# A change to a kernel

A Trainium2 kernel in Tile for eight cores. Each change is traced through the code before it is run; then its result is given, and at the end why.

## The inputs

From the reference program:

~~~python
kernel_name = 'mk_seq_preln_d1_jaxref_r4_ef20d3'
~~~

The reference program's inputs, by name, type and shape, before any split over the cores:

~~~text
L0_attn_x: bfloat16 [8, 1024, 256]
L0_attn_in_proj_w: bfloat16 [1024, 256]
L0_attn_conv_w: bfloat16 [512, 1, 4]
L0_attn_x_proj_w: bfloat16 [96, 512]
L0_attn_dt_proj_w: bfloat16 [512, 64]
L0_attn_dt_proj_b: bfloat16 [512]
L0_attn_A_log: bfloat16 [512, 16]
L0_attn_D: bfloat16 [512]
L0_attn_out_proj_w: bfloat16 [256, 512]
L0_ffn_Ws1: bfloat16 [256, 128]
L0_ffn_Ws2: bfloat16 [128, 256]
L0_ffn_W1: bfloat16 [8, 256, 128]
L0_ffn_W2: bfloat16 [8, 128, 256]
L0_ffn_Wr: bfloat16 [256, 8]
~~~

## The kernel

This version passes the check below.

~~~python
import concourse.bass as bass
from concourse import mybir
from concourse.libnrt import PhysicalAddress, get_dma_mask_from_physical, logical_to_physical_core_id
from concourse.masks import make_identity
BF = mybir.dt.bfloat16
F32 = mybir.dt.float32
AF = mybir.ActivationFunctionType
OP = mybir.AluOpType
CHUNKS = [256, 512, 256]
L, DM, ED, NS, R, K, NE, FF = 1024, 256, 512, 16, 64, 4, 8, 128
NI = ED // 128
GROUPS = [list(range(8))]
def input_shard_spec():
    return {"L0_attn_x": (("core_a", "core_b", "hbm"), None, None)}
def kernel(tc, ins, outs):
    nc = tc.nc
    out = outs[0]
    PS = bass.MemoryType.PSUM
    with (
        tc.tile_pool(name="const", bufs=1) as cp,
        tc.tile_pool(name="pre", bufs=2) as pp,
        tc.tile_pool(name="scan", bufs=4) as sp,
        tc.tile_pool(name="post", bufs=2) as qp,
        tc.tile_pool(name="dram", bufs=2, space=bass.MemoryType.DRAM) as dp,
        tc.tile_pool(name="psb", bufs=2, space=PS) as psb,
        tc.tile_pool(name="psy", bufs=1, space=PS) as psy,
        tc.tile_pool(name="psw", bufs=3, space=PS) as psw,
    ):
        x = ins["L0_attn_x"]
        xs = cp.tile([128, 8, DM], BF, name="xs")
        def load_x(c):
            nc.sync.dma_start(
                out=xs[:, 2 * c : 2 * c + 2, :],
                in_=x[0, 256 * c : 256 * c + 256, :].rearrange("(j p) d -> p j d", p=128),
            )
        win = cp.tile([128, 2, NI, DM], BF, name="win")
        wsrc = ins["L0_attn_in_proj_w"].rearrange("(h p i) d -> p h i d", h=2, p=128)
        convw = cp.tile([128, NI, K], BF, name="convw")
        xw = cp.tile([96, ED], BF, name="xw")
        dtw = cp.tile([128, NI, R], BF, name="dtw")
        alog = cp.tile([128, NI, NS], BF, name="alog")
        dtb_b = cp.tile([128, NI], BF, name="dtb_b")
        dsk = cp.tile([128, NI], BF, name="dsk")
        wo = cp.tile([128, 2, ED], BF, name="wo")
        w1 = cp.tile([128, 2, NE + 1, FF], BF, name="w1")
        w2 = cp.tile([128, NE + 1, DM], BF, name="w2")
        wr = cp.tile([128, 2, NE], BF, name="wr")
        ident = cp.tile([128, 128], BF, name="ident")
        mhalf = cp.tile([128, 1], F32, name="mhalf")
        sel = cp.tile([NE, NE, 128], BF, name="sel")
        wk = cp.tile([128, 2, K, NI, 128], BF, name="wk")
        wz = cp.tile([128, 2, NI, 128], BF, name="wz")
        xwT = cp.tile([128, NI, 96], BF, name="xwT")
        dtwT = cp.tile([R, NI, 128], BF, name="dtwT")
        aneg = cp.tile([128, NI, NS], F32, name="aneg")
        dtb = cp.tile([128, NI], F32, name="dtb")
        diagD = cp.tile([128, NI, 128], BF, name="diagD")
        xnT = cp.tile([128, 2, 3 + L], BF, name="xnT")
        hlast = cp.tile([128, NI, NS], BF, name="hlast")
        woT = cp.tile([128, NI, DM], BF, name="woT")
        def ln_stats(src, NT, pool, tag):
            st = pool.tile([128, NT, nc.vector.BN_STATS_DIM], F32, name="st" + tag)
            mv = pool.tile([128, NT, 2], F32, name="mv" + tag)
            for j in range(NT):
                nc.vector.bn_stats(st[:, j, :], src[:, j, :])
                nc.vector.bn_aggr(mv[:, j, :], st[:, j, :])
            rs = pool.tile([128, NT], F32, name="rs" + tag)
            nc.vector.tensor_scalar_add(rs[:], mv[:, :, 1], 1.0e-5)
            nc.gpsimd.tensor_tensor(out=rs[:], in0=rs[:], in1=mhalf[:].to_broadcast([128, NT]), op=OP.pow)
            return mv, rs
        def ln_apply(src, NT, dst, mv, rs):
            for j in range(NT):
                nc.vector.tensor_scalar(
                    out=dst[:, j, :], in0=src[:, j, :], scalar1=mv[:, j, 0:1], scalar2=rs[:, j : j + 1],
                    op0=OP.subtract, op1=OP.mult,
                )
        def norm_transpose(xn, NT):
            ps = psw.tile([128, 2, NT * 128], BF, name="w")
            for a in range(2):
                for j in range(NT):
                    nc.tensor.transpose(ps[:, a, j * 128 : j * 128 + 128], xn[:, j, a * 128 : a * 128 + 128], ident[:])
            return ps
        def diag_vector(dst, src, n):
            nc.vector.tensor_tensor(
                out=dst, in0=ident[:].unsqueeze(1).to_broadcast([128, n, 128]),
                in1=src.unsqueeze(2).to_broadcast([128, n, 128]), op=OP.mult,
            )
        def diag_pool(dst, src, n):
            nc.gpsimd.affine_select(
                dst, src.unsqueeze(2).to_broadcast([128, n, 128]),
                pattern=[[0, n], [1, 128]], compare_op=OP.is_equal, fill=0.0, base=0, channel_multiplier=-1,
            )
        def silu2(dst, ps):
            th = pp.tile([128, ps.shape[1]], F32, name="th")
            nc.scalar.activation(th[:], ps[:], AF.Tanh, scale=0.5)
            nc.vector.scalar_tensor_tensor(out=dst, in0=th[:], scalar=1.0, in1=ps[:], op0=OP.add, op1=OP.mult)
        def conv(s, i):
            t0, T = s["t0"], s["T"]
            ps = psw.tile([128, T], F32, name="w")
            for q in range(2 * K):
                a, k = q // K, q % K
                nc.tensor.matmul(
                    ps[:], lhsT=wk[:, a, k, i, :], rhs=xnT[:, a, t0 + k : t0 + k + T],
                    start=(q == 0), stop=(q == 2 * K - 1),
                )
            return ps
        def zproj(s, i):
            t0, T = s["t0"], s["T"]
            ps = psw.tile([128, T], F32, name="w")
            for a in range(2):
                nc.tensor.matmul(ps[:], lhsT=wz[:, a, i, :], rhs=xnT[:, a, 3 + t0 : 3 + t0 + T], start=(a == 0), stop=(a == 1))
            return ps
        def xproj(s):
            T, NT, xc = s["T"], s["NT"], s["xc"]
            pd = psw.tile([96, T], F32, name="w")
            for i in range(NI):
                nc.tensor.matmul(pd[:], lhsT=xwT[:, i, :], rhs=xc[:, i, :], start=(i == 0), stop=(i == NI - 1))
            pb = psw.tile([128, NT, NS], F32, name="w")
            for j in range(NT):
                for i in range(NI):
                    nc.tensor.matmul(
                        pb[:, j, :], lhsT=xc[:, i, j * 128 : j * 128 + 128], rhs=xwT[:, i, R : R + NS],
                        start=(i == 0), stop=(i == NI - 1),
                    )
            return pd, pb
        def c_rows(s, dbc):
            T = s["T"]
            cdr = dp.tile([NS, T], BF, name="cdr")
            nc.sync.dma_start(out=cdr[:], in_=dbc[80:96, :])
            cbc = s["cbc"] = pp.tile([128, NS, T], BF, name="cbc", tag=f"cbc{T}", bufs=1)
            nc.sync.dma_start(out=cbc[:], in_=cdr[:].flatten().partition_broadcast(128))
        def soft(s, i, dbc):
            pt = psw.tile([128, s["T"]], F32, name="w")
            nc.tensor.matmul(pt[:], lhsT=dtwT[:, i, :], rhs=dbc[0:R, :], start=True, stop=True)
            nc.scalar.activation(s["delta"][:, i, :], pt[:], AF.Softplus, bias=dtb[:, i : i + 1])
        def dx_transpose(s, j, dx):
            px = psw.tile([128, NI, 128], BF, name="w")
            for i in range(NI):
                nc.tensor.transpose(px[:, i, :], dx[:, i, j * 128 : j * 128 + 128], ident[:])
            return px
        def tiles(s):
            T, NT = s["T"], s["T"] // 128
            s["NT"], s["j0"] = NT, s["t0"] // 128
            s["xc"] = pp.tile([128, NI, T], BF, name="xc", tag=f"xc{T}", bufs=1)
            s["delta"] = pp.tile([128, NI, T], F32, name="delta", tag=f"delta{T}", bufs=1)
            s["diagb"] = pp.tile([128, NT, NS, 128], BF, name="diagb", tag=f"diagb{T}", bufs=1)
            s["dxT"] = pp.tile([128, NT, NI, 128], BF, name="dxT", tag=f"dxT{T}", bufs=1)
            s["a0"] = None
        def spin(n):
            t = psy.tile([128, 128], F32, name="y")
            for _ in range(n):
                nc.tensor.matmul(t[:], lhsT=ident[:], rhs=ident[:], start=True, stop=True)
        def startup(s, nxt):
            T, NT = s["T"], s["T"] // 128
            load_x(0)
            nc.scalar.dma_start(out=win[:, 0], in_=wsrc[:, 0])
            nc.sync.dma_start(out=convw[:], in_=ins["L0_attn_conv_w"].rearrange("(p i) o k -> p i (o k)", p=128))
            nc.vector.memset(mhalf[:], -0.5)
            warm = pp.tile([128, 1], F32, name="warm")
            nc.scalar.activation(warm[:], mhalf[:], AF.Exp)
            make_identity(nc, ident[:])
            spin(30)
            nc.scalar.dma_start(out=win[:, 1], in_=wsrc[:, 1])
            nc.sync.dma_start(out=xw[:], in_=ins["L0_attn_x_proj_w"][:, :])
            nc.sync.dma_start(out=dtw[:], in_=ins["L0_attn_dt_proj_w"].rearrange("(p i) r -> p i r", p=128))
            load_x(1)
            load_x(2)
            nc.vector.memset(xnT[:, :, 0:3], 0.0)
            dg = [pp.tile([128, K, 128], BF, name="dg", bufs=4) for i in range(NI)]
            st0 = ln_stats(xs[:, 0:NT, :], NT, pp, "")
            diag_vector(dg[0][:], convw[:, 0, :], K)
            diag_vector(dg[1][:], convw[:, 1, :], K)
            diag_pool(dg[2][:], convw[:, 2, :], K)
            diag_pool(dg[3][:], convw[:, 3, :], K)
            nc.gpsimd.dma_start(out=alog[:], in_=ins["L0_attn_A_log"].rearrange("(p i) n -> p i n", p=128))
            nc.gpsimd.dma_start(out=dtb_b[:], in_=ins["L0_attn_dt_proj_b"].rearrange("(p i) -> p i", p=128))
            nc.gpsimd.dma_start(out=dsk[:], in_=ins["L0_attn_D"].rearrange("(p i) -> p i", p=128))
            xn = pp.tile([128, NT, DM], BF, name="xn")
            ln_apply(xs[:, 0:NT, :], NT, xn, *st0)
            def taps(i, ps):
                for a in range(2):
                    nc.tensor.matmul(ps[a], lhsT=win[:, 0, i, a * 128 : a * 128 + 128], rhs=dg[i][:], start=True, stop=True)
            def taps_out(i, ps):
                (nc.scalar.copy if i == 0 else nc.vector.tensor_copy)(wk[:, 0, :, i, :], ps[0])
                nc.scalar.copy(wk[:, 1, :, i, :], ps[1])
            def big():
                t = psb.tile([128, 2, K, 128], F32, name="b")
                return [t[:, 0], t[:, 1]]
            pt = [big(), big()]
            taps(0, pt[0])
            taps(1, pt[1])
            taps_out(0, pt[0])
            px = norm_transpose(xn, NT)
            pt.append([psw.tile([128, K, 128], F32, name="w")[:] for _ in range(2)])
            taps(2, pt[2])
            taps_out(1, pt[1])
            nc.vector.tensor_copy(xnT[:, :, 3 : 3 + T], px[:])
            pt.append(big())
            taps(3, pt[3])
            taps_out(2, pt[2])
            taps_out(3, pt[3])
            pc = [conv(s, 0)]
            px = psw.tile([128, NI, 96], BF, name="w")
            for i in range(NI):
                nc.tensor.transpose(px[:, i, :], xw[:, i::NI], ident[0:96, 0:96])
            nc.vector.tensor_scalar_mul(xwT[:], px[:], 0.5)
            pc.append(conv(s, 1))
            silu2(s["xc"][:, 0, :], pc[0])
            px = psw.tile([R, NI, 128], BF, name="w")
            for i in range(NI):
                nc.tensor.transpose(px[:, i, :], dtw[:, i, :], ident[:])
            nc.vector.tensor_copy(dtwT[:], px[:])
            pc.append(conv(s, 2))
            silu2(s["xc"][:, 1, :], pc[1])
            pc.append(conv(s, 3))
            silu2(s["xc"][:, 2, :], pc[2])
            silu2(s["xc"][:, 3, :], pc[3])
            nc.vector.tensor_copy(dtb[:], dtb_b[:])
            pz = psb.tile([128, 2, NI, 128], F32, name="b")
            for a in range(2):
                for i in range(NI):
                    nc.tensor.matmul(pz[:, a, i, :], lhsT=win[:, 1, i, a * 128 : a * 128 + 128], rhs=ident[:], start=True, stop=True)
            pd, pb = xproj(s)
            nc.scalar.activation(aneg[:], alog[:], AF.Exp)
            dbc = pp.tile([96, T], BF, name="dbc")
            nc.vector.tensor_copy(dbc[:], pd[:])
            bt = pp.tile([128, NT, NS], BF, name="bt")
            nc.vector.tensor_copy(bt[:], pb[:])
            c_rows(s, dbc)
            for i in range(NI):
                soft(s, i, dbc)
            spin(20)
            nc.vector.tensor_scalar_mul(aneg[:], aneg[:], -1.0)
            diagb, dxT, delta = s["diagb"], s["dxT"], s["delta"]
            diag_vector(diagb[:, 1, 0:4, :], bt[:, 1, 0:4], 4)
            for n in (0, 4):
                diag_pool(diagb[:, 0, n : n + 4, :], bt[:, 0, n : n + 4], 4)
            dx = pp.tile([128, NI, T], BF, name="dx", bufs=1)
            for i in range(NI):
                nc.vector.tensor_tensor(out=dx[:, i, :], in0=delta[:, i, :], in1=s["xc"][:, i, :], op=OP.mult)
            nc.vector.memset(delta[:, :, 0:1], 1.0e30)
            for j in range(NT):
                px = dx_transpose(s, j, dx)
                nc.vector.tensor_copy(dxT[:, j], px[:])
            s["ready"] = True
            diag_vector(diagb[:, 1, 4:8, :], bt[:, 1, 4:8], 4)
            diag_pool(diagb[:, 0, 8:16, :], bt[:, 0, 8:16], 8)
            diag_pool(diagb[:, 1, 8:16, :], bt[:, 1, 8:16], 8)
            unit_decay(units[0])
            unit_input(units[0])
            for a in range(2):
                nc.scalar.copy(wz[:, a], pz[:, a])
            unit_decay(units[1])
            spin(16)
            nxt["stats"] = ln_stats(xs[:, 2:4, :], 2, pp, "")
        def rest_loads():
            load_x(3)
            nc.sync.dma_start(out=wo[:], in_=ins["L0_attn_out_proj_w"].rearrange("(a p) e -> p a e", p=128))
            w1src = ins["L0_ffn_W1"].rearrange("e (a p) f -> p a e f", p=128)
            for a in range(2):
                nc.sync.dma_start(out=w1[:, a, 0:NE, :], in_=w1src[:, a])
            nc.sync.dma_start(out=w1[:, :, NE, :], in_=ins["L0_ffn_Ws1"].rearrange("(a p) f -> p a f", p=128))
            nc.sync.dma_start(out=w2[:, 0:NE, :], in_=ins["L0_ffn_W2"].rearrange("e f d -> f e d"))
            nc.sync.dma_start(out=w2[:, NE, :], in_=ins["L0_ffn_Ws2"][:, :])
            nc.sync.dma_start(out=wr[:], in_=ins["L0_ffn_Wr"].rearrange("(a p) e -> p a e", p=128))
        def later_weights():
            ps = psw.tile([128, NI, DM], BF, name="w")
            for i in range(NI):
                for a in range(2):
                    nc.tensor.transpose(ps[:, i, a * 128 : a * 128 + 128], wo[:, a, i::NI], ident[:])
            yield
            nc.scalar.activation(woT[:], ps[:], AF.Copy, scale=0.25)
            nc.gpsimd.tensor_copy(sel[:], ident[0:NE, 0:NE].unsqueeze(2).to_broadcast([NE, NE, 128]))
            yield
        def norm1(t0, st=None):
            j0 = t0 // 128
            xn = pp.tile([128, 2, DM], BF, name="xn")
            if st is None:
                st = ln_stats(xs[:, j0 : j0 + 2, :], 2, pp, "")
                yield
            ln_apply(xs[:, j0 : j0 + 2, :], 2, xn, *st)
            yield
            ps = norm_transpose(xn, 2)
            yield
            nc.scalar.copy(xnT[:, :, 3 + t0 : 3 + t0 + 256], ps[:])
        def pre(s):
            T = s["T"]
            tiles(s)
            NT, xc, delta, dxT, diagb = s["NT"], s["xc"], s["delta"], s["dxT"], s["diagb"]
            ps = None
            for i in range(NI):
                if ps is not None:
                    silu2(xc[:, i - 1, :], ps)
                ps = conv(s, i)
                yield
            silu2(xc[:, NI - 1, :], ps)
            yield
            pd, pb = xproj(s)
            yield
            dbc = pp.tile([96, T], BF, name="dbc")
            nc.scalar.copy(dbc[:], pd[:])
            bt = pp.tile([128, NT, NS], BF, name="bt")
            nc.scalar.copy(bt[:], pb[:])
            c_rows(s, dbc)
            HN = NS // 2
            for j in range(NT):
                if j % 4 == 1:
                    btf = pp.tile([128, NS], F32, name="btf")
                    nc.vector.tensor_copy(btf[:], pb[:, j, :])
                    for n in range(NS):
                        nc.vector.tensor_scalar_mul(diagb[:, j, n, :], ident[:], btf[:, n : n + 1])
                elif j % 4 == 3:
                    btf = pp.tile([128, NS], F32, name="btf")
                    nc.vector.tensor_copy(btf[:], pb[:, j, :])
                    s["diag_act"] = (j, btf)
                else:
                    for nh in range(2):
                        n = slice(nh * HN, nh * HN + HN)
                        diag_pool(diagb[:, j, n, :], bt[:, j, n], HN)
            yield
            dx = pp.tile([128, NI, T], BF, name="dx", bufs=1)
            for i in range(NI):
                soft(s, i, dbc)
                nc.gpsimd.tensor_tensor(out=dx[:, i, :], in0=delta[:, i, :], in1=xc[:, i, :], op=OP.mult)
            dfirst = pp.tile([128, NI], F32, name="dfirst")
            nc.scalar.copy(dfirst[:], delta[:, :, 0])
            yield
            nc.gpsimd.memset(delta[:, :, 0:1], 1.0e30)
            a0 = pp.tile([128, NI, NS], F32, name="a0")
            for i in range(NI):
                nc.scalar.activation(a0[:, i, :], aneg[:, i, :], AF.Exp, scale=dfirst[:, i : i + 1])
            yield
            for j in range(0, NT, 2):
                px = [dx_transpose(s, j + q, dx) for q in range(2)]
                yield
                for q in range(2):
                    nc.scalar.copy(dxT[:, j + q], px[q][:])
                if j + 3 == NT - 1:
                    q, btf = s["diag_act"]
                    for n in range(NS):
                        nc.scalar.activation(diagb[:, q, n, :], ident[:], AF.Copy, scale=btf[:, n : n + 1])
            s["a0"] = a0
            s["ready"] = True
            yield
        def gate(s):
            T = s["T"]
            zs = s["zs"] = pp.tile([128, NI, T], BF, name="zs", tag=f"zs{T}", bufs=1)
            ps = None
            for i in range(NI + 1):
                if ps is not None:
                    silu2(zs[:, i - 1, :], ps)
                if i < NI:
                    ps = zproj(s, i)
                yield
        def unit_decay(u):
            s, i, g = u["s"], u["i"], u["g"]
            T, NG = s["T"], 1024 // s["T"]
            a = u["a"] = sp.tile([128, NG, T], F32, name="a")
            for n in range(NG):
                nc.scalar.activation(a[:, n, :], s["delta"][:, i, :], AF.Exp, scale=aneg[:, i, g * NG + n : g * NG + n + 1])
        def unit_input(u):
            s, i, g = u["s"], u["i"], u["g"]
            T, NT, NG = s["T"], s["NT"], 1024 // s["T"]
            carries = s["a0"] is not None
            if carries and g == 0:
                cy = s["cy"] = sp.tile([128, NS], BF, name="cy")
                nc.gpsimd.tensor_tensor(out=cy[:], in0=s["a0"][:, i, :], in1=hlast[:, i, :], op=OP.mult)
            b = u["b"] = psb.tile([128, NG, T], F32, name="b")
            NB = 512 // T
            for bk in range(NG // NB):
                ns = slice(bk * NB, bk * NB + NB)
                nn = slice(g * NG + bk * NB, g * NG + bk * NB + NB)
                for j in range(NT):
                    nc.tensor.matmul(
                        b[:, ns, j * 128 : j * 128 + 128], lhsT=s["dxT"][:, j, i, :], rhs=s["diagb"][:, j, nn, :],
                        start=(j == 0), stop=(j == NT - 1) and not carries, skip_group_check=True,
                    )
                if carries:
                    nc.tensor.matmul(b[:, ns, 0], lhsT=ident[:], rhs=s["cy"][:, nn], start=False, stop=True, skip_group_check=True)
        def unit_scan(u):
            s, i, g = u["s"], u["i"], u["g"]
            T, NG = s["T"], 1024 // s["T"]
            n0 = g * NG
            h = sp.tile([128, NG, T], BF, name="h", bufs=3)
            nc.vector.tensor_tensor_scan(
                out=h[:].rearrange("p n t -> p (n t)"), data0=u["a"][:].rearrange("p n t -> p (n t)"),
                data1=u["b"][:].rearrange("p n t -> p (n t)"), initial=0.0, op0=OP.mult, op1=OP.add,
            )
            hc = u["hc"] = sp.tile([128, NG, T], BF, name="hc", bufs=5)
            eng = nc.vector if u["k"] + 1 == len(units) else nc.gpsimd
            eng.tensor_tensor(out=hc[:], in0=h[:], in1=s["cbc"][:, n0 : n0 + NG, :], op=OP.mult)
            if s["c"] + 1 < nch:
                nc.gpsimd.tensor_copy(hlast[:, i, n0 : n0 + NG], h[:, :, T - 1])
        def unit_sum(u):
            s, i, g = u["s"], u["i"], u["g"]
            T, NG = s["T"], 1024 // s["T"]
            n0 = g * NG
            if g == 0:
                s["y"] = psy.tile([128, T], F32, name="y")
                nc.tensor.matmul(s["y"][:], lhsT=diagD[:, i, :], rhs=s["xc"][:, i, :], start=True, stop=False)
            y = s["y"]
            for n in range(NG):
                nc.tensor.matmul(y[:], lhsT=ident[:], rhs=u["hc"][:, n, :], start=False, stop=(n0 + n == NS - 1))
            if n0 + NG == NS:
                if i == 0:
                    s["yg"] = pp.tile([128, NI, T], BF, name="yg", tag=f"yg{T}", bufs=1)
                nc.vector.tensor_tensor(out=s["yg"][:, i, :], in0=y[:], in1=s["zs"][:, i, :], op=OP.mult)
        def mix(s, j):
            ps = psw.tile([128, DM], F32, name="w")
            nc.tensor.matmul(ps[:], lhsT=ident[:], rhs=xs[:, s["j0"] + j, :], start=True, stop=False)
            for i in range(NI):
                nc.tensor.matmul(ps[:], lhsT=s["yg"][:, i, j * 128 : j * 128 + 128], rhs=woT[:, i, :], start=False, stop=(i == NI - 1))
            return ps
        def logits(s, xT):
            NT = s["NT"]
            ps = psw.tile([128, NT, NE], F32, name="w")
            for j in range(NT):
                for a in range(2):
                    nc.tensor.matmul(ps[:, j, :], lhsT=xT[:, a, j * 128 : j * 128 + 128], rhs=wr[:, a, :], start=(a == 0), stop=(a == 1))
            return ps
        def gap(s, ps):
            NT = s["NT"]
            lg = qp.tile([128, NT, NE], F32, name="lg")
            nc.vector.tensor_copy(lg[:], ps[:])
            mx = qp.tile([128, NT, 8], F32, name="mx")
            for j in range(NT):
                nc.vector.max(mx[:, j, :], lg[:, j, :])
            pr = qp.tile([128, NT], F32, name="pr")
            nc.vector.tensor_tensor(out=pr[:], in0=mx[:, :, 1], in1=mx[:, :, 0], op=OP.subtract)
            return lg, mx, pr
        def bias(s, lg, mx, pr):
            NT = s["NT"]
            nc.scalar.activation(pr[:], pr[:], AF.Exp)
            mk = qp.tile([128, NT, NE], F32, name="mk")
            nc.vector.tensor_tensor(out=mk[:], in0=lg[:], in1=mx[:, :, 0:1].to_broadcast([128, NT, NE]), op=OP.is_ge)
            nc.vector.tensor_scalar(out=pr[:], in0=pr[:], scalar1=1.0, scalar2=1.0, op0=OP.add, op1=OP.is_le)
            nc.vector.tensor_tensor(out=mk[:], in0=mk[:], in1=pr[:].unsqueeze(2).to_broadcast([128, NT, NE]), op=OP.mult)
            mb = qp.tile([128, NT, NE], BF, name="mb")
            nc.vector.tensor_scalar(out=mb[:], in0=mk[:], scalar1=1.0, scalar2=1.0e30, op0=OP.subtract, op1=OP.mult)
            return mb
        def bias_transpose(s, mb):
            ps = psw.tile([NE, s["T"]], BF, name="w")
            for j in range(s["NT"]):
                nc.tensor.transpose(ps[:, j * 128 : j * 128 + 128], mb[:, j, :], ident[:])
            return ps
        def up(ps, m, xT):
            for a in range(2):
                nc.tensor.matmul(ps, lhsT=w1[:, a, m, :], rhs=xT[:, a, :], start=(a == 0), stop=(a == 1 and m == NE), skip_group_check=True)
        def masked(ps, m, mT):
            if m < NE:
                nc.tensor.matmul(ps, lhsT=sel[:, m, :], rhs=mT[:], start=False, stop=True, skip_group_check=True)
        def down(j, hT, ps):
            for m in ORDER:
                nc.tensor.matmul(ps[:], lhsT=hT[:, m, j * 128 : j * 128 + 128], rhs=w2[:, m, :], start=(m == ORDER[0]), stop=(m == ORDER[-1]))
        def post(s):
            T, NT = s["T"], s["NT"]
            x1 = qp.tile([128, NT, DM], F32, name="x1", bufs=1)
            ps = None
            for j in range(NT + 1):
                if ps is not None:
                    nc.scalar.copy(x1[:, j - 1, :], ps[:])
                if j < NT:
                    ps = mix(s, j)
                yield
            stt = ln_stats(x1, NT, qp, "2")
            yield
            xn = qp.tile([128, NT, DM], BF, name="xn2", bufs=1)
            ln_apply(x1, NT, xn, *stt)
            yield
            yield
            xT = qp.tile([128, 2, T], BF, name="xT", bufs=1)
            ps = norm_transpose(xn, NT)
            yield
            nc.scalar.copy(xT[:], ps[:])
            yield
            ps = logits(s, xT)
            g = gap(s, ps)
            yield
            yield
            mb = bias(s, *g)
            yield
            ps = bias_transpose(s, mb)
            yield
            mT = qp.tile([NE, T], BF, name="mT")
            nc.scalar.copy(mT[:], ps[:])
            yield
            hT = qp.tile([128, NE + 1, T], BF, name="hT", bufs=1)
            ps = None
            for q in range(len(ORDER) + 1):
                if ps is not None:
                    m = ORDER[q - 1]
                    r = qp.tile([128, T], BF, name="r")
                    nc.scalar.activation(r[:], ps[:], AF.Relu)
                    if T == 512 and m % 2:
                        nc.vector.tensor_tensor(out=hT[:, m, :], in0=r[:], in1=r[:], op=OP.mult)
                    else:
                        nc.scalar.activation(hT[:, m, :], r[:], AF.Square)
                if q < len(ORDER):
                    ps = psw.tile([128, T], F32, name="w")
                    up(ps[:], ORDER[q], xT)
                    masked(ps[:], ORDER[q], mT)
                yield
            fin = qp.tile([128, NT, DM], BF, name="fin", bufs=1)
            for j in range(NT):
                ps = psw.tile([128, DM], F32, name="w")
                down(j, hT, ps)
                nc.vector.tensor_tensor(out=fin[:, j, :], in0=ps[:], in1=x1[:, j, :], op=OP.add)
                yield
            send(s, fin)
            yield
        def last_post(s):
            T, NT = s["T"], s["NT"]
            x1 = qp.tile([128, NT, DM], F32, name="x1", bufs=1)
            ps = [mix(s, j) for j in range(NT)]
            for j in range(NT):
                nc.scalar.copy(x1[:, j, :], ps[j][:])
            stt = ln_stats(x1, NT, qp, "2")
            xn = qp.tile([128, NT, DM], BF, name="xn2", bufs=1)
            ln_apply(x1, NT, xn, *stt)
            xT = qp.tile([128, 2, T], BF, name="xT", bufs=1)
            ps = norm_transpose(xn, NT)
            nc.scalar.copy(xT[:, 0], ps[:, 0])
            nc.vector.tensor_copy(xT[:, 1], ps[:, 1])
            g = gap(s, logits(s, xT))
            pre_act = {NE: psy.tile([128, T], F32, name="y")[:]}
            big = [psb.tile([128, 4, T], F32, name="b") for _ in range(2)]
            for m in range(NE):
                pre_act[m] = big[m // 4][:, m % 4, :]
            up(pre_act[NE], NE, xT)
            def ups(lo, hi):
                for q in range(lo, hi, 2):
                    for a in range(2):
                        for m in (q, q + 1):
                            nc.tensor.matmul(
                                pre_act[m], lhsT=w1[:, a, m, :], rhs=xT[:, a, :], start=(a == 0 and m == q), stop=False, skip_group_check=True
                            )
            ups(0, 4)
            mb = bias(s, *g)
            ps = bias_transpose(s, mb)
            ups(4, NE)
            mT = qp.tile([NE, T], BF, name="mT")
            nc.vector.tensor_copy(mT[:], ps[:])
            hT = qp.tile([128, NE + 1, T], BF, name="hT", bufs=1)
            for m in ORDER:
                masked(pre_act[m], m, mT)
            for m in ORDER:
                r = qp.tile([128, T], F32, name="rl", bufs=4)
                nc.scalar.activation(r[:], pre_act[m], AF.Relu)
                nc.vector.scalar_tensor_tensor(out=hT[:, m, :], in0=pre_act[m], scalar=0.0, in1=r[:], op0=OP.max, op1=OP.mult)
            fin = qp.tile([128, NT, DM], BF, name="fin", bufs=1)
            pf = [psw.tile([128, DM], F32, name="w") for j in range(NT)]
            for m in ORDER:
                for j in range(NT):
                    nc.tensor.matmul(pf[j][:], lhsT=hT[:, m, j * 128 : j * 128 + 128], rhs=w2[:, m, :], start=(m == ORDER[0]), stop=(m == ORDER[-1]))
            for j in range(NT):
                nc.vector.tensor_tensor(out=fin[:, j, :], in0=pf[j][:], in1=x1[:, j, :], op=OP.add)
            for _ in receive(st[1]):
                pass
            send(s, fin)
        def send(s, fin):
            c, t0, T, NT = s["c"], s["t0"], s["T"], s["NT"]
            for arm in tc.SwitchCoreId([mybir.EngineType.Pool]):
                rank = arm.logical % 8
                root = arm.logical - rank
                phys = [logical_to_physical_core_id(root + q, arm.node_id_4) for q in range(8)]
                assert phys[rank] == arm.pa.phys
                if rank != 0:
                    pa = PhysicalAddress.from_phys(phys[0], node_id=arm.node_id_4)
                    cc.remote_dma(
                        every[c][rank].rearrange("(j p) d -> p j d", p=128), fin[:], remote_sem=cc.sems[c], pid=pa.pnc, routing_id=pa.rid,
                        dma_engine_mask=get_dma_mask_from_physical(phys[rank], phys[0]),
                    )
            nc.sync.dma_start(out=out[0, t0 : t0 + T, :].rearrange("(j p) d -> p j d", p=128), in_=fin[:])
        def receive(s):
            c, t0, T, NT = s["c"], s["t0"], s["T"], s["NT"]
            ev = every[c]
            for arm in tc.SwitchCoreId([mybir.EngineType.Pool, mybir.EngineType.SP]):
                rank = arm.logical % 8
                root = arm.logical - rank
                phys = [logical_to_physical_core_id(root + q, arm.node_id_4) for q in range(8)]
                if rank == 0:
                    inc = sum(get_dma_mask_from_physical(p, phys[0]).bit_count() for p in phys[1:])
                    if c == 0:
                        cc.wait_entry_barrier(synchronizes=[e[:] for e in every])
                    cc.wait_inc(cc.sems[c], inc, acquire=[ev[:]])
                    nc.sync.dma_start(out=out[1:8, t0 : t0 + T, :], in_=ev[1:8])
            yield
        LAG = 3
        ORDER = [NE] + list(range(NE))
        nch = len(CHUNKS)
        t0s = [sum(CHUNKS[:c]) for c in range(nch)]
        every = [dp.tile([8, CHUNKS[c], DM], BF, name=f"every{c}", bufs=1) for c in range(nch)]
        st = [dict(c=c, t0=t0s[c], T=CHUNKS[c]) for c in range(nch)]
        units = [
            dict(s=st[c], i=i, g=g) for c in range(nch) for i in range(NI) for g in range(NS * CHUNKS[c] // 1024)
        ]
        for k, u in enumerate(units):
            u["k"] = k
        def chain(*gens):
            for g in gens:
                yield from g
        def sub(c):
            if c == 1:
                g = norm1(t0s[1] + 256)
                h = norm1(t0s[1], st[1]["stats"])
                done = object()
                while (next(h, done), next(g, done)) != (done, done):
                    yield
            else:
                yield from norm1(t0s[c])
        def dprep():
            diag_pool(diagD[:], dsk[:], NI)
            yield
        def idle(n):
            for _ in range(n):
                yield
        work = [
            [(chain(dprep(), gate(st[0])), 2), (chain(sub(1), pre(st[1]), gate(st[1])), 1)],
            [(chain(gate(st[1]), sub(2), pre(st[2]), gate(st[2])), 1), (chain(later_weights(), idle(2), post(st[0]), idle(4), receive(st[0])), 1)],
            [(chain(idle(5), post(st[1])), 2)],
        ]
        work[0][1] = (chain(sub(1), pre(st[1])), 1)
        E = mybir.EngineType
        with tc.collective(replica_groups=GROUPS, shared_outs=[e[:] for e in every], sems=nch) as cc:
            with tc.manual_schedule(engines={E.Activation, E.PE, E.DVE, E.Pool}):
                tiles(st[0])
                startup(st[0], st[1])
            rest_loads()
            with tc.manual_schedule(engines={E.Activation, E.PE, E.Pool}):
                for k, u in enumerate(units):
                    c = u["s"]["c"]
                    for v, fn in ((k + 2, unit_decay), (k + 1, unit_input)):
                        if v < len(units):
                            assert "ready" in units[v]["s"], (k, v)
                            fn(units[v])
                    unit_scan(u)
                    if k >= LAG:
                        unit_sum(units[k - LAG])
                    for g, r in work[c]:
                        for _ in range(r + (r == 1 and k < 3)):
                            next(g, None)
                    if k + 1 == len(units) or units[k + 1]["s"]["c"] != c:
                        for g, _ in work[c]:
                            print("left", c, sum(1 for _ in g))
                for u in units[-LAG:]:
                    unit_sum(u)
                last_post(st[2])
                for _ in receive(st[2]):
                    pass
~~~

## The check

Each version is built for the chip and then run in the instruction-level simulator with its race detector on. The run must end, and the outputs must be finite and agree with the reference within bounds. A version can fail by a data race, a semaphore race, a deadlock, NaN or inf, wrong values, a read of memory that it has not written, or a refusal by the build. The simulator fills memory that was never written with NaN and refuses most reads of bytes that still belong to an earlier tile. Tile gives a tile its slot at its first write; tiles of one tag take their slots in the order in which the code first writes them, while other ready work may be reordered; a deadlock over slots is found when the kernel is built.

## Change 1, to the kernel above

~~~diff
--- before.py
+++ after.py
@@ -47,6 +47,7 @@
         wr = cp.tile([128, 2, NE], BF, name="wr")
         ident = cp.tile([128, 128], BF, name="ident")
         mhalf = cp.tile([128, 1], F32, name="mhalf")
+        eps = cp.tile([128, 1], F32, name="eps")
         sel = cp.tile([NE, NE, 128], BF, name="sel")
         wk = cp.tile([128, 2, K, NI, 128], BF, name="wk")
         wz = cp.tile([128, 2, NI, 128], BF, name="wz")
@@ -156,14 +157,15 @@
             nc.scalar.dma_start(out=win[:, 0], in_=wsrc[:, 0])
             nc.sync.dma_start(out=convw[:], in_=ins["L0_attn_conv_w"].rearrange("(p i) o k -> p i (o k)", p=128))
             nc.vector.memset(mhalf[:], -0.5)
+            nc.vector.memset(eps[:], 1.0e-5)
             warm = pp.tile([128, 1], F32, name="warm")
             nc.scalar.activation(warm[:], mhalf[:], AF.Exp)
             make_identity(nc, ident[:])
             spin(30)
             nc.scalar.dma_start(out=win[:, 1], in_=wsrc[:, 1])
+            load_x(1)
             nc.sync.dma_start(out=xw[:], in_=ins["L0_attn_x_proj_w"][:, :])
             nc.sync.dma_start(out=dtw[:], in_=ins["L0_attn_dt_proj_w"].rearrange("(p i) r -> p i r", p=128))
-            load_x(1)
             load_x(2)
             nc.vector.memset(xnT[:, :, 0:3], 0.0)
             dg = [pp.tile([128, K, 128], BF, name="dg", bufs=4) for i in range(NI)]
@@ -177,6 +179,7 @@
             nc.gpsimd.dma_start(out=dsk[:], in_=ins["L0_attn_D"].rearrange("(p i) -> p i", p=128))
             xn = pp.tile([128, NT, DM], BF, name="xn")
             ln_apply(xs[:, 0:NT, :], NT, xn, *st0)
+            sta = ln_stats(xs[:, 2:4, :], 2, pp, "")
             def taps(i, ps):
                 for a in range(2):
                     nc.tensor.matmul(ps[a], lhsT=win[:, 0, i, a * 128 : a * 128 + 128], rhs=dg[i][:], start=True, stop=True)
@@ -213,7 +216,10 @@
             pc.append(conv(s, 2))
             silu2(s["xc"][:, 1, :], pc[1])
             pc.append(conv(s, 3))
+            stb = ln_stats(xs[:, 4:6, :], 2, pp, "")
             silu2(s["xc"][:, 2, :], pc[2])
+            xna, xnb = [pp.tile([128, 2, DM], BF, name="xn") for _ in range(2)]
+            ln_apply(xs[:, 2:4, :], 2, xna, *sta)
             silu2(s["xc"][:, 3, :], pc[3])
             nc.vector.tensor_copy(dtb[:], dtb_b[:])
             pz = psb.tile([128, 2, NI, 128], F32, name="b")
@@ -229,7 +235,8 @@
             c_rows(s, dbc)
             for i in range(NI):
                 soft(s, i, dbc)
-            spin(20)
+            pna = norm_transpose(xna, 2)
+            spin(12)
             nc.vector.tensor_scalar_mul(aneg[:], aneg[:], -1.0)
             diagb, dxT, delta = s["diagb"], s["dxT"], s["delta"]
             diag_vector(diagb[:, 1, 0:4, :], bt[:, 1, 0:4], 4)
@@ -239,6 +246,7 @@
             for i in range(NI):
                 nc.vector.tensor_tensor(out=dx[:, i, :], in0=delta[:, i, :], in1=s["xc"][:, i, :], op=OP.mult)
             nc.vector.memset(delta[:, :, 0:1], 1.0e30)
+            ln_apply(xs[:, 4:6, :], 2, xnb, *stb)
             for j in range(NT):
                 px = dx_transpose(s, j, dx)
                 nc.vector.tensor_copy(dxT[:, j], px[:])
@@ -251,8 +259,10 @@
             for a in range(2):
                 nc.scalar.copy(wz[:, a], pz[:, a])
             unit_decay(units[1])
-            spin(16)
-            nxt["stats"] = ln_stats(xs[:, 2:4, :], 2, pp, "")
+            pnb = norm_transpose(xnb, 2)
+            for q, pn in enumerate((pna, pnb)):
+                nc.vector.tensor_copy(xnT[:, :, 3 + T + 256 * q : 3 + T + 256 * q + 256], pn[:])
+            spin(8)
         def rest_loads():
             load_x(3)
             nc.sync.dma_start(out=wo[:], in_=ins["L0_attn_out_proj_w"].rearrange("(a p) e -> p a e", p=128))
@@ -310,21 +320,26 @@
                     for n in range(NS):
                         nc.vector.tensor_scalar_mul(diagb[:, j, n, :], ident[:], btf[:, n : n + 1])
                 elif j % 4 == 3:
-                    btf = pp.tile([128, NS], F32, name="btf")
-                    nc.vector.tensor_copy(btf[:], pb[:, j, :])
-                    s["diag_act"] = (j, btf)
+                    btl = pp.tile([128, NS], F32, name="btf")
+                    nc.vector.tensor_copy(btl[:], pb[:, j, :])
                 else:
                     for nh in range(2):
                         n = slice(nh * HN, nh * HN + HN)
                         diag_pool(diagb[:, j, n, :], bt[:, j, n], HN)
+            def diag_act(q):
+                if NT == 4:
+                    for n in range(4 * q, 4 * q + 4):
+                        nc.scalar.activation(diagb[:, 3, n, :], ident[:], AF.Copy, scale=btl[:, n : n + 1])
             yield
             dx = pp.tile([128, NI, T], BF, name="dx", bufs=1)
             for i in range(NI):
                 soft(s, i, dbc)
-                nc.gpsimd.tensor_tensor(out=dx[:, i, :], in0=delta[:, i, :], in1=xc[:, i, :], op=OP.mult)
+                (nc.vector if i % 2 else nc.gpsimd).tensor_tensor(out=dx[:, i, :], in0=delta[:, i, :], in1=xc[:, i, :], op=OP.mult)
             dfirst = pp.tile([128, NI], F32, name="dfirst")
             nc.scalar.copy(dfirst[:], delta[:, :, 0])
-            yield
+            diag_act(0)
+            yield
+            diag_act(1)
             nc.gpsimd.memset(delta[:, :, 0:1], 1.0e30)
             a0 = pp.tile([128, NI, NS], F32, name="a0")
             for i in range(NI):
@@ -332,13 +347,10 @@
             yield
             for j in range(0, NT, 2):
                 px = [dx_transpose(s, j + q, dx) for q in range(2)]
+                diag_act(2 + j // 2)
                 yield
                 for q in range(2):
                     nc.scalar.copy(dxT[:, j + q], px[q][:])
-                if j + 3 == NT - 1:
-                    q, btf = s["diag_act"]
-                    for n in range(NS):
-                        nc.scalar.activation(diagb[:, q, n, :], ident[:], AF.Copy, scale=btf[:, n : n + 1])
             s["a0"] = a0
             s["ready"] = True
             yield
@@ -358,6 +370,9 @@
             a = u["a"] = sp.tile([128, NG, T], F32, name="a")
             for n in range(NG):
                 nc.scalar.activation(a[:, n, :], s["delta"][:, i, :], AF.Exp, scale=aneg[:, i, g * NG + n : g * NG + n + 1])
+            if u["k"] + 1 == len(units):
+                lnw = sp.tile([128, 1], F32, name="lnw", bufs=1)
+                nc.scalar.activation(lnw[:], eps[:], AF.Ln)
         def unit_input(u):
             s, i, g = u["s"], u["i"], u["g"]
             T, NT, NG = s["T"], s["NT"], 1024 // s["T"]
@@ -381,7 +396,7 @@
             s, i, g = u["s"], u["i"], u["g"]
             T, NG = s["T"], 1024 // s["T"]
             n0 = g * NG
-            h = sp.tile([128, NG, T], BF, name="h", bufs=3)
+            h = sp.tile([128, NG, T], BF, name="h", bufs=4)
             nc.vector.tensor_tensor_scan(
                 out=h[:].rearrange("p n t -> p (n t)"), data0=u["a"][:].rearrange("p n t -> p (n t)"),
                 data1=u["b"][:].rearrange("p n t -> p (n t)"), initial=0.0, op0=OP.mult, op1=OP.add,
@@ -455,13 +470,12 @@
         def post(s):
             T, NT = s["T"], s["NT"]
             x1 = qp.tile([128, NT, DM], F32, name="x1", bufs=1)
-            ps = None
-            for j in range(NT + 1):
-                if ps is not None:
-                    nc.scalar.copy(x1[:, j - 1, :], ps[:])
-                if j < NT:
-                    ps = mix(s, j)
-                yield
+            for j in range(0, NT, 2):
+                ps = [mix(s, j + q) for q in range(2)]
+                yield
+                for q in range(2):
+                    nc.scalar.copy(x1[:, j + q, :], ps[q][:])
+            yield
             stt = ln_stats(x1, NT, qp, "2")
             yield
             xn = qp.tile([128, NT, DM], BF, name="xn2", bufs=1)
@@ -511,12 +525,20 @@
         def last_post(s):
             T, NT = s["T"], s["NT"]
             x1 = qp.tile([128, NT, DM], F32, name="x1", bufs=1)
-            ps = [mix(s, j) for j in range(NT)]
-            for j in range(NT):
-                nc.scalar.copy(x1[:, j, :], ps[j][:])
-            stt = ln_stats(x1, NT, qp, "2")
+            po = [mix(s, j) for j in range(NT)]
+            sn = qp.tile([128, NT, nc.vector.BN_STATS_DIM], F32, name="st2")
+            mv = qp.tile([128, NT, 2], F32, name="mv2")
+            rs = qp.tile([128, NT], F32, name="rs2")
             xn = qp.tile([128, NT, DM], BF, name="xn2", bufs=1)
-            ln_apply(x1, NT, xn, *stt)
+            for j in range(NT):
+                nc.vector.bn_stats(sn[:, j, :], po[j][:])
+                nc.vector.bn_aggr(mv[:, j, :], sn[:, j, :])
+            nc.scalar.activation(rs[:], mv[:, :, 1], AF.Ln, bias=eps[:])
+            nc.scalar.activation(rs[:], rs[:], AF.Exp, scale=-0.5)
+            for j in range(NT):
+                nc.scalar.copy(x1[:, j, :], po[j][:])
+            ln_apply(x1, NT, xn, mv, rs)
+            spin(24)
             xT = qp.tile([128, 2, T], BF, name="xT", bufs=1)
             ps = norm_transpose(xn, NT)
             nc.scalar.copy(xT[:, 0], ps[:, 0])
@@ -537,21 +559,25 @@
             ups(0, 4)
             mb = bias(s, *g)
             ps = bias_transpose(s, mb)
-            ups(4, NE)
             mT = qp.tile([NE, T], BF, name="mT")
             nc.vector.tensor_copy(mT[:], ps[:])
+            ups(4, 6)
             hT = qp.tile([128, NE + 1, T], BF, name="hT", bufs=1)
-            for m in ORDER:
+            for m in range(4):
                 masked(pre_act[m], m, mT)
-            for m in ORDER:
+            ups(6, 8)
+            for m in range(4, 8):
+                masked(pre_act[m], m, mT)
+            LAST = [NE, 0, 2, 1, 3, 4, 6, 5, 7]
+            for m in LAST:
                 r = qp.tile([128, T], F32, name="rl", bufs=4)
                 nc.scalar.activation(r[:], pre_act[m], AF.Relu)
                 nc.vector.scalar_tensor_tensor(out=hT[:, m, :], in0=pre_act[m], scalar=0.0, in1=r[:], op0=OP.max, op1=OP.mult)
             fin = qp.tile([128, NT, DM], BF, name="fin", bufs=1)
             pf = [psw.tile([128, DM], F32, name="w") for j in range(NT)]
-            for m in ORDER:
+            for m in LAST:
                 for j in range(NT):
-                    nc.tensor.matmul(pf[j][:], lhsT=hT[:, m, j * 128 : j * 128 + 128], rhs=w2[:, m, :], start=(m == ORDER[0]), stop=(m == ORDER[-1]))
+                    nc.tensor.matmul(pf[j][:], lhsT=hT[:, m, j * 128 : j * 128 + 128], rhs=w2[:, m, :], start=(m == LAST[0]), stop=(m == LAST[-1]))
             for j in range(NT):
                 nc.vector.tensor_tensor(out=fin[:, j, :], in0=pf[j][:], in1=x1[:, j, :], op=OP.add)
             for _ in receive(st[1]):
@@ -599,15 +625,6 @@
         def chain(*gens):
             for g in gens:
                 yield from g
-        def sub(c):
-            if c == 1:
-                g = norm1(t0s[1] + 256)
-                h = norm1(t0s[1], st[1]["stats"])
-                done = object()
-                while (next(h, done), next(g, done)) != (done, done):
-                    yield
-            else:
-                yield from norm1(t0s[c])
         def dprep():
             diag_pool(diagD[:], dsk[:], NI)
             yield
@@ -615,11 +632,10 @@
             for _ in range(n):
                 yield
         work = [
-            [(chain(dprep(), gate(st[0])), 2), (chain(sub(1), pre(st[1]), gate(st[1])), 1)],
-            [(chain(gate(st[1]), sub(2), pre(st[2]), gate(st[2])), 1), (chain(later_weights(), idle(2), post(st[0]), idle(4), receive(st[0])), 1)],
-            [(chain(idle(5), post(st[1])), 2)],
+            [(chain(dprep(), gate(st[0])), 2), (pre(st[1]), 1)],
+            [(chain(gate(st[1]), norm1(t0s[2]), pre(st[2]), gate(st[2])), 1), (chain(later_weights(), idle(2), post(st[0]), idle(4), receive(st[0])), 1)],
+            [(chain(idle(6), post(st[1])), 2)],
         ]
-        work[0][1] = (chain(sub(1), pre(st[1])), 1)
         E = mybir.EngineType
         with tc.collective(replica_groups=GROUPS, shared_outs=[e[:] for e in every], sems=nch) as cc:
             with tc.manual_schedule(engines={E.Activation, E.PE, E.DVE, E.Pool}):
@@ -634,16 +650,20 @@
                             assert "ready" in units[v]["s"], (k, v)
                             fn(units[v])
                     unit_scan(u)
+                    for g, r in work[c]:
+                        for _ in range(r):
+                            next(g, None)
                     if k >= LAG:
                         unit_sum(units[k - LAG])
-                    for g, r in work[c]:
-                        for _ in range(r + (r == 1 and k < 3)):
-                            next(g, None)
                     if k + 1 == len(units) or units[k + 1]["s"]["c"] != c:
                         for g, _ in work[c]:
-                            print("left", c, sum(1 for _ in g))
+                            if c + 1 < nch:
+                                for _ in g:
+                                    pass
                 for u in units[-LAG:]:
                     unit_sum(u)
+                for _ in work[nch - 1][0][0]:
+                    pass
                 last_post(st[2])
                 for _ in receive(st[2]):
                     pass
~~~

### Trace

1. The hunks, in order.
- `eps`: new const tile, with a memset.
- Startup: `load_x(1)` moves earlier. `sta`, `stb`, `xna`, `xnb` are new (tags st, mv, rs, xn). `pna`, `pnb` are new psw tiles. Spins shrink, and `xnT` columns for chunk 1 are written here.
- `pre`: `btl`, `diag_act` quarters, and odd `dx` products on VectorE.
- `unit_decay`: `lnw` at the last unit.
- `h`: bufs 3 to 4.
- `post`: mixes in pairs.
- `last_post`: statistics from PSUM, Ln/Exp, `spin(24)`, reordered `ups`/`masked`, `LAST`.
- `sub` removed, `work` rebuilt, generators run before `unit_sum`, drains changed.

2. Who writes `xnT` for chunk 1, now that `sub(1)` is gone? T is 256. `xnT[:, :, 3 + T + 256 * q : ...]` gives columns 259..514 and 515..770. Chunk 1 covers rows 256..767, which with the offset of 3 is 259..770. The sources are `xs[:, 2:4]` and `xs[:, 4:6]`, filled by `load_x(1)` and `load_x(2)`, both issued before the statistics. The first taps read columns 256..258 from chunk 0. Coverage is exact.

3. Do the rotating SBUF tags hold? Tag xn has two slots for `xn`, `xna`, `xnb`. The third is first written after `norm_transpose(xn, NT)`, so slot 0 can be released by earlier work. For mv/rs, `st0` is consumed by the first `ln_apply` before `stb` needs a third tile, and `sta` stays in the other slot. No wait points forward in the VectorE order.

4. Can `pna` starve psw (three banks)? It is written after the four `soft` tiles, whose ScalarE reads precede it in code. It is held to the final copies. The two `dx_transpose` tiles take the other two slots and are each copied by VectorE before `pnb` is written. `pnb` then takes a freed one, since Tile allocates from a free pool. `pz` and unit 0's `b` use the two psb buffers, and `pz` is freed by the ScalarE copies before a third `b` is needed. No cycle.

5. `pre(st[1])`, NT=4. `btl` is set at j=3. `diag_act` runs with q=0, 1, 2, 3 (the last two from `2 + j // 2`, j=0 and 2), giving n=0..3, 4..7, 8..11, 12..15. All of `diagb[:, 3]` is written before `ready`. With NT=2 the guard skips the undefined `btl`. The VectorE `dx` product has both inputs in SBUF, and the delta memset on GpSimd follows it through tile dependencies.

6. Does the `assert "ready"` hold? `pre(st[1])` sets it on its 12th step, at k=11; unit 16 is wanted at k=14. For chunk 2: gate 5 steps, norm1 3 yields, then `ready` at the 11th step of `pre`, 19 in all, so k=34; unit 48 is wanted at k=46. Both hold.

7. Is `yg` or `zs` read early, given that generators now precede `unit_sum`? Chunk 0's last sum is at k=18; `post(st[0])` mixes first at k=20, after two later_weights steps and `idle(2)`. Chunk 1's last sum is at k=50; `idle(6)` at two per trip uses k=48, 49, 50, so mixing starts at k=51. `zs` of chunk 1 finishes at k=20 and is first read at k=26. `diagD` is made at k=0 and read at k=3.

8. psw during chunk 1, with two generators holding tiles across yields. k=20 and 21: two mix tiles, while the other generator holds none. k=26: conv plus norm_transpose, two. k=29: `pd`, `pb`, two. k=33: two dx transposes plus one `up` tile, three exactly. At k=34 the first action is the ScalarE copies of the transposes, then Relu frees the third before another is written. Trip k=31 passes four `soft` tiles through one at a time before `bias_transpose`. In chunk 0, zproj and conv hold one each. It fits.

9. SBUF space is near the limit, so bytes per partition. Const 43,264 with `eps` padded to 32. Pre: 17,664 for the small and double-buffered tags plus 86,016 for the chunk-sized tags = 103,680. Scan: a 16,384, cy 128, h 8,192, hc 10,240, lnw 32 = 34,976. Post: 28,928. Sum 210,848. The Trainium skill's SBUF page puts usable space near 208 KiB; about 2,000 bytes remain. It closes, although narrowly. PSUM stays at 4+1+3 banks.

10. `last_post`. `po` holds two psw tiles; `bn_stats` reads one PSUM input and ScalarE copies `x1` later. The chain Ln with bias `eps`, then Exp with scale -0.5, gives (var+1e-5)^-0.5. `eps` was memset in startup. `spin(24)` takes the psy tile after the last `yg` product, and the NE tile takes it after the spin. `lnw` is written and never read, harmless.

11. Accumulation bits. `ups(4, 6)`, then masks 0..3, `ups(6, 8)`, masks 4..7. A pair q, q+1 fills one 2 KiB bank (2 × 256 fp32). Only m=q, a=0 starts; m=q+1 then meets clear bits and overwrites, as the PSUM page of the Trainium skill describes. Each mask follows both `a` passes of its bank, and no later start touches that bank. `LAST` lists all nine members once, with start at NE and stop at 7.

12. Drains. Chunk 1's second generator needs 34 steps and gets 32, then the drain completes `receive(st[0])`. `post(st[1])` plus `idle(6)` is 33 steps against 32; the added drain before `last_post` performs its final step, `send`. So `x1`, `hT` and `fin` (one buffer each) are past use in code order, and `receive(st[1])` still follows its own send. Semaphore lines are untouched.

13. Weighing: the schedule counts, slots and values all close. The riskiest access is `pna` held across the dx transposes, closed by the VectorE `dxT` copies ahead of `pnb`. The narrow space total is the remaining doubt. The forecast is a pass.

Verdict before the run: it passes the check (chance of passing: 86 in 100).

### Result

The version passed the check.

## Why change 1 passed

A near version read memory that it had not written, or went out of bounds:

~~~text
concourse.bass_interp.WorkerFailure: Worker process crashed during simulation: 1 (exit code 1), 3 (exit code 1)
Worker 1 raised RuntimeError: Attempt to read data for sbuf tensor yg_1341 (id: 189) accessed memory that's uninitialized
(The other workers' errors are in this exception's `raised`, and on stderr.)
~~~

From that version to this one:

~~~diff
--- before.py
+++ after.py
@@ -635,5 +635,5 @@
             [(chain(dprep(), gate(st[0])), 2), (pre(st[1]), 1)],
             [(chain(gate(st[1]), norm1(t0s[2]), pre(st[2]), gate(st[2])), 1), (chain(later_weights(), idle(2), post(st[0]), idle(4), receive(st[0])), 1)],
-            [(chain(idle(5), post(st[1])), 2)],
+            [(chain(idle(6), post(st[1])), 2)],
         ]
         E = mybir.EngineType
~~~

The tightest point is the start of `post(st[1])`. Chunk 1 owns units 16 to 47. Unit 47 is summed at k=50, and that sum writes the last slice, `s["yg"][:, 3, :]`. The change moves the generator loop ahead of `unit_sum(units[k - LAG])`, so anything a generator emits at k=50 precedes that write in code order. With `idle(6)` at two steps per trip, trips 48, 49 and 50 only idle. The first `mix` comes at k=51, after the write.

With `idle(5)`, the second step of k=50 already enters `post`, whose `mix` reads `yg` for all four i while slice 3 has no write before it. No write has been traced yet, so there is nothing for the read to depend on. That fits the message, an uninitialized read of `yg_1341`. The message does not name the chunk; it is chunk 1's `yg`, since the `idle` count is the only line that differs and it delays only `post(st[1])`, which reads no other `yg`.

In the starting kernel `idle(5)` was safe because `unit_sum` came before the generators in each trip. The rule comes from the code order and the message: the producer must be emitted before the reader.

On a chip. No chip run of this version is shown, and a pass in the simulator leaves that open.

The trace in hindsight. Step 7 decided it, with the right trips: last sum at k=50, first mix at k=51.

Step 8 is false in "before `bias_transpose`": that transpose is emitted at k=30, so its tile is already held when the four `soft` tiles pass at k=31. One held tile leaves two of the three banks, so the step's conclusion stands.

Step 12 is false in "is 33 steps against 32". `post(st[1])` has 28 steps, so with `idle(6)` there are 34. The drain therefore runs the j=3 `down` as well as `send`, not only the "final step".

The byte total of 210,848 recounts correctly when `BN_STATS_DIM`, which is not printed, is taken as 6; the pass settles the doubt about space for the build.

To carry over. When a change moves hand-stepped generators ahead of the producer in the same loop trip, recount the first reader's trip against the last writer's trip, because a delay that was just enough before may now be one step short.
